# A change to a kernel

A Trainium2 kernel in Tile. Each change is traced through the code before it is run; then its result is given, and at the end why.

## The inputs

From the reference program:

~~~python
kernel_name = 'mk_seq_postln_d2_jaxref_r8_9fad40'
~~~

The reference program's inputs, by name, type and shape:

~~~text
L0_attn_x: float32 [32, 256, 128]
L0_attn_Wq: float32 [128, 128]
L0_attn_Wk: float32 [128, 128]
L0_attn_Wv: float32 [128, 128]
L0_attn_Wp: float32 [128, 128]
L0_attn_bp: float32 [128]
L0_attn_rel_embed: float32 [256, 128]
L0_ffn_router_w: float32 [128, 14]
L0_ffn_rms_w: float32 [14, 128]
L0_ffn_w1: float32 [14, 128, 256]
L0_ffn_w2: float32 [14, 256, 128]
L0_ffn_rms_w_s: float32 [2, 128]
L0_ffn_w1_s: float32 [2, 128, 256]
L0_ffn_w2_s: float32 [2, 256, 128]
L1_attn_ln1_g: float32 [128]
L1_attn_ln1_b: float32 [128]
L1_attn_Wk: float32 [128, 128]
L1_attn_Wv: float32 [128, 128]
L1_attn_Wr: float32 [128, 128]
L1_attn_Wo: float32 [128, 128]
L1_attn_time_decay: float32 [128]
L1_attn_time_first: float32 [128]
L1_attn_mix_k: float32 [128]
L1_attn_mix_v: float32 [128]
L1_attn_mix_r: float32 [128]
L1_attn_ln2_g: float32 [128]
L1_attn_ln2_b: float32 [128]
L1_attn_Wfk: float32 [128, 512]
L1_attn_Wfv: float32 [512, 128]
L1_attn_Wfr: float32 [128, 128]
L1_ffn_ln1_w: float32 [128]
L1_ffn_ln1_b: float32 [128]
L1_ffn_in_proj_w: float32 [384, 128]
L1_ffn_in_proj_b: float32 [384]
L1_ffn_out_proj_w: float32 [128, 128]
L1_ffn_out_proj_b: float32 [128]
L1_ffn_ln2_w: float32 [128]
L1_ffn_ln2_b: float32 [128]
L1_ffn_router_w: float32 [8, 128]
L1_ffn_w1: float32 [8, 128, 256]
L1_ffn_w2: float32 [8, 256, 128]
~~~

## The kernel

This version passes the check below. Parts that the changes do not touch are left out, as marked.

~~~python
import math
from contextlib import ExitStack
import concourse.bass as bass
import concourse.tile as tile
from concourse import mybir
from concourse.masks import make_identity
F32 = mybir.dt.float32
AF = mybir.ActivationFunctionType
ALU = mybir.AluOpType
AX = mybir.AxisListType
PSUM = bass.MemoryType.PSUM
P = 128
B, N, D, NH, HD = 32, 256, 128, 16, 8
OCT = 4
OB = 8
NT = 16
QS = 1.0 / math.sqrt(HD)
LN_EPS = 1e-5
def bc(ap, shape):
    return ap.to_broadcast(list(shape))
class Kernel:
    def __init__(self, ctx, tc, ins, out):
        self.ctx, self.tc, self.nc = ctx, tc, tc.nc
        self.ins, self.out = ins, out
        self.turn = 0
        self.cst = ctx.enter_context(tc.tile_pool(name="cst", bufs=1))
        self.small = ctx.enter_context(tc.tile_pool(name="small", bufs=2))
        self.constants()
        self.X = [
            self.cst.tile([P, NT, D], F32, tag=f"X{o}", name=f"X{o}") for o in range(OCT)
        ]
        self.load_x(0)
    def load_x(self, o):
        src = self.ins["L0_attn_x"][OB * o : OB * (o + 1)]
        self.nc.sync.dma_start(out=self.X[o], in_=src.rearrange("b (f p) c -> p (b f) c", p=P))
    def constants(self):
        nc, cst = self.nc, self.cst
        self.ident = cst.tile([P, P], F32, tag="ident", name="ident")
        make_identity(nc, self.ident)
        self.eps = {}
        for key, v in (("ln", LN_EPS), ("rms", 1.1920929e-07)):
            t = cst.tile([P, 1], F32, tag=f"eps_{key}", name=f"eps_{key}")
            nc.gpsimd.memset(t, v)
            self.eps[key] = t
        self.m16 = self.block_mask("m16", 16)
        self.m4 = self.block_mask("m4", 4)
    def block_mask(self, name, n):
# ... lines 48 to 51 left out
        nc.gpsimd.affine_select(
            out=t, in_=t, compare_op=ALU.is_ge, fill=0.0, base=0,
            pattern=[[-w, n]], channel_multiplier=1,
        )
        nc.gpsimd.affine_select(
            out=t, in_=t, compare_op=ALU.is_ge, fill=0.0, base=w - 1,
            pattern=[[w, n]], channel_multiplier=-1,
        )
        return t
    def causal(self, name, w, neg, tmp):
        nc = self.nc
        n = P // w
        m = tmp.tile([P, n, w], F32, tag="causal", name=f"{name}_m")
        nc.gpsimd.memset(m, neg)
        nc.gpsimd.affine_select(
            out=m, in_=m, compare_op=ALU.is_gt, fill=0.0, base=0,
            pattern=[[w, n], [1, w]], channel_multiplier=-1,
        )
        nc.gpsimd.affine_select(
            out=m, in_=m, compare_op=ALU.is_ge, fill=0.0, base=0,
            pattern=[[-w, n], [0, w]], channel_multiplier=1,
        )
        nc.gpsimd.affine_select(
            out=m, in_=m, compare_op=ALU.is_ge, fill=0.0, base=w - 1,
            pattern=[[w, n], [0, w]], channel_multiplier=-1,
        )
        t = self.cst.tile([P, w], F32, tag=name, name=name)
        nc.vector.tensor_reduce(t, m.rearrange("p r j -> p j r"), AX.X, ALU.add)
        return t
    def copy(self, out, in_):
        self.turn += 1
        if self.turn % 2:
            self.nc.scalar.copy(out, in_)
        else:
            self.nc.vector.tensor_copy(out, in_)
    def affine(self, out, in_, scale, bias):
        self.turn += 1
        if self.turn % 2:
            self.nc.scalar.activation(out, in_, AF.Identity, bias=bias, scale=scale)
        else:
            self.nc.vector.tensor_scalar(out, in_, scale, bias, ALU.mult, ALU.add)
    def col(self, name):
        ap = self.ins[name]
# ... lines 95 to 97 left out
    def row(self, name, pool=None):
        t = (pool or self.w).tile([P, D], F32, tag=f"r_{name}", name=f"r_{name}")
        self.nc.sync.dma_start(out=t, in_=self.ins[name].partition_broadcast(P))
        return t
    def mat(self, name, pool=None):
        ap = self.ins[name]
        t = (pool or self.w).tile(list(ap.shape), F32, tag=f"w_{name}", name=f"w_{name}")
        self.nc.sync.dma_start(out=t, in_=ap)
        return t
    def stat(self, tag, shape):
        return self.small.tile([P, *shape], F32, tag=tag, name=tag)
    def inv_std(self, total, eps, n):
        sd = self.stat("sd", [n])
        self.nc.scalar.activation(sd, total, AF.Sqrt, bias=self.eps[eps], scale=1.0 / D)
        r = self.stat("rstd", [n])
        self.nc.vector.reciprocal(r, sd)
        return r
    def square_sum(self, x, sq, n):
        self.nc.scalar.activation(sq, x, AF.Square)
        v = self.stat("vsum", [n])
        self.nc.vector.tensor_reduce(v, sq, AX.X, ALU.add)
        return v
    def normalize(self, out, x, sq, n):
        nc = self.nc
        shape = [P, n, D]
        s = self.stat("lnsum", [n])
        nc.vector.tensor_reduce(s, x, AX.X, ALU.add)
        m = self.stat("lnmean", [n])
        nc.vector.tensor_scalar(m, s, 1.0 / D, None, ALU.mult)
        nc.gpsimd.tensor_sub(out, x, bc(m.unsqueeze(2), shape))
        r = self.inv_std(self.square_sum(out, sq, n), "ln", n)
        nc.vector.tensor_tensor(out, out, bc(r.unsqueeze(2), shape), ALU.mult)
    def transposes(self, pool, tag, src, take):
        n = src.shape[1]
        for t0 in range(0, n, 4):
            k = min(4, n - t0)
            ps = pool.tile([P, 4, P], F32, tag=tag, name=f"tr_{tag}")
            for t in range(k):
                self.nc.tensor.transpose(ps[:, t, :], src[:, t0 + t, :], self.ident)
            take(t0, ps[:, :k, :])
    def softmax_small(self, out, logits, n, e):
        nc = self.nc
        shape = [P, n, e]
        m = self.stat("smm", [n])
        nc.vector.tensor_reduce(m, logits, AX.X, ALU.max)
        nc.vector.tensor_tensor(out, logits, bc(m.unsqueeze(2), shape), ALU.subtract)
        nc.scalar.activation(out, out, AF.Exp)
        s = self.stat("sms", [n])
        nc.vector.tensor_reduce(s, out, AX.X, ALU.add)
        r = self.stat("smr", [n])
        nc.vector.reciprocal(r, s)
        nc.vector.tensor_tensor(out, out, bc(r.unsqueeze(2), shape), ALU.mult)
    def top2(self, probs, irev, n, e):
        nc = self.nc
        shape = [P, n, e]
        ir = bc(irev.unsqueeze(1), shape)
        def first_max(p, tag):
            m = self.stat("t2m", [n])
            nc.vector.tensor_reduce(m, p, AX.X, ALU.max)
            c = self.stat("t2c", [n, e])
            nc.vector.tensor_tensor(c, p, bc(m.unsqueeze(2), shape), ALU.is_equal)
            nc.vector.tensor_tensor(c, c, ir, ALU.mult)
            f = self.stat("t2f", [n])
            nc.vector.tensor_reduce(f, c, AX.X, ALU.max)
            sel = self.stat(tag, [n, e])
            nc.vector.tensor_tensor(sel, ir, bc(f.unsqueeze(2), shape), ALU.is_equal)
            return sel
        s1 = first_max(probs, "t2s1")
        rest = self.stat("t2r", [n, e])
        nc.vector.scalar_tensor_tensor(rest, s1, -2.0, probs, ALU.mult, ALU.add)
        s2 = first_max(rest, "t2s2")
        nc.vector.tensor_tensor(s1, s1, s2, ALU.add)
        return s1
    def iota_rev(self, e):
        t = self.w.tile([P, e], F32, tag=f"irev{e}", name=f"irev{e}")
        self.nc.gpsimd.iota(
            t, pattern=[[-1, e]], base=e, channel_multiplier=0,
# ... lines 175 to 405 stand in the diff
        w, ins = self.w, self.ins
        self.rms = w.tile([P, 16], F32, tag="rms", name="rms")
        nc.sync.dma_start(out=self.rms[:, 0:14], in_=ins["rmsT"])
        nc.sync.dma_start(out=self.rms[:, 14:16], in_=ins["rmssT"])
        self.router0 = self.mat("L0_ffn_router_w")
        self.r_mats = {
            n: self.mat(f"L1_attn_{n}") for n in ("Wk", "Wv", "Wr", "Wo", "Wfk", "Wfr")
        }
        self.wfv = w.tile([P, 4, D], F32, tag="wfv", name="wfv")
        nc.sync.dma_start(
            out=self.wfv, in_=ins["L1_attn_Wfv"].rearrange("(k p) e -> p k e", p=P)
        )
        self.r_cols = {
            n: self.col(f"L1_attn_{n}")
            for n in (
                "ln1_g", "ln1_b", "ln2_g", "ln2_b", "time_decay", "time_first",
                "mix_k", "mix_v", "mix_r",
            )
        }
        self.f_cols = {n: self.col(f"L1_ffn_{n}") for n in ("ln1_w", "ln1_b", "ln2_w", "ln2_b")}
        self.f_bias = w.tile([P, 3], F32, tag="f_bias", name="f_bias")
        nc.sync.dma_start(
            out=self.f_bias, in_=ins["L1_ffn_in_proj_b"].rearrange("(k p) -> p k", p=P)
        )
        self.in_proj = self.mat("inT")
        self.out_proj = self.mat("outT")
        self.out_bias = self.row("L1_ffn_out_proj_b")
        self.router1 = self.mat("router1T")
    def experts(self, pools, xt, acc, gates, w1, w2, n_gated, n_plain, func):
        nc = self.nc
        ps_h, ps_y, work = pools
        def up(e):
            parts = []
            for c in range(2):
                ps = ps_h.tile([P, 512], F32, tag="h", name="ps_h")
                nc.tensor.matmul(
                    ps, w1[:, e, P * c : P * (c + 1)], xt, start=True, stop=True
                )
                a = work.tile([P, 512], F32, tag="hid", name="hid", bufs=6)
                nc.scalar.activation(a, ps, func)
                parts.append(a)
            return parts
        def down(e, parts):
            y = ps_y.tile([P, 4, D], F32, tag="y", name="ps_y")
            for t in range(4):
                for c in range(2):
                    nc.tensor.matmul(
                        y[:, t, :], parts[c][:, P * t : P * (t + 1)], w2[:, e, c, :],
                        start=(c == 0), stop=(c == 1),
                    )
            if e >= n_gated:
                nc.vector.tensor_tensor(acc, acc, y, ALU.add)
                return
            for t in range(4):
                nc.vector.scalar_tensor_tensor(
                    acc[:, t, :], y[:, t, :], gates[:, t, e : e + 1], acc[:, t, :],
                    ALU.mult, ALU.add,
                )
        last = None
        for e in range(n_gated + n_plain):
            parts = up(e)
            if last is not None:
                down(*last)
            last = (e, parts)
        down(*last)
    def moe0(self):
        nc, tc, ins = self.nc, self.tc, self.ins
        with ExitStack() as ctx:
            wp = ctx.enter_context(tc.tile_pool(name="m_w", bufs=1))
            work = ctx.enter_context(tc.tile_pool(name="m_2", bufs=2))
            ps_t = ctx.enter_context(tc.tile_pool(name="m_t", bufs=2, space=PSUM))
            ps_h = ctx.enter_context(tc.tile_pool(name="m_h", bufs=3, space=PSUM))
            ps_y = ctx.enter_context(tc.tile_pool(name="m_y", bufs=3, space=PSUM))
            w1 = wp.tile([P, 16, 256], F32, tag="w1", name="w1")
            w2 = wp.tile([P, 16, 2, D], F32, tag="w2", name="w2")
            for e in range(16):
                a, b = (
                    (ins["L0_ffn_w1"][e], ins["L0_ffn_w2"][e])
                    if e < 14
                    else (ins["L0_ffn_w1_s"][e - 14], ins["L0_ffn_w2_s"][e - 14])
# ... lines 486 to 490 left out
                nc.gpsimd.tensor_scalar(
                    w1[:, e, :], w1[:, e, :], self.rms[:, e : e + 1], None, ALU.mult
                )
            irev = self.iota_rev(14)
            def route(o):
                x = self.X[o]
                xh = work.tile([P, NT, D], F32, tag="xh", name="xh", bufs=1)
                ms = self.square_sum(x, xh, NT)
                r = self.inv_std(ms, "rms", NT)
                nc.gpsimd.tensor_mul(xh, x, bc(r.unsqueeze(2), [P, NT, D]))
                xt = work.tile([P, NT, P], F32, tag="xt", name="xt", bufs=1)
                xht = work.tile([P, NT, P], F32, tag="xht", name="xht")
                self.transposes(ps_t, "t", x, lambda t0, ps: self.copy(xt[:, t0 : t0 + 4], ps))
                lg = ps_t.tile([P, NT, 14], F32, tag="t", name="ps_lg")
                for t in range(NT):
                    nc.tensor.matmul(lg[:, t, :], xt[:, t, :], self.router0, start=True, stop=True)
                self.transposes(ps_t, "t", xh, lambda t0, ps: self.copy(xht[:, t0 : t0 + 4], ps))
                pr = work.tile([P, NT, 14], F32, tag="pr", name="pr")
                self.softmax_small(pr, lg, NT, 14)
                sel = self.top2(pr, irev, NT, 14)
                nc.vector.tensor_tensor(pr, pr, sel, ALU.mult)
                s = self.stat("gs", [NT])
                nc.vector.tensor_reduce(s, pr, AX.X, ALU.add)
                nc.vector.tensor_scalar(s, s, 1e-9, None, ALU.add)
                rg = self.stat("gr", [NT])
                nc.vector.reciprocal(rg, s)
                nc.vector.tensor_tensor(pr, pr, bc(rg.unsqueeze(2), [P, NT, 14]), ALU.mult)
                return xht, pr
            ahead = route(0)
            for o in range(OCT):
                x = self.X[o]
                xht, pr = ahead
                if o + 1 < OCT:
                    ahead = route(o + 1)
                for t0 in range(0, NT, 4):
                    self.experts(
                        (ps_h, ps_y, work),
                        xht[:, t0 : t0 + 4].rearrange("p t n -> p (t n)"),
                        x[:, t0 : t0 + 4], pr[:, t0 : t0 + 4], w1, w2, 14, 2, AF.Silu,
                    )
                sq = work.tile([P, NT, D], F32, tag="sq", name="sq")
                self.normalize(x, x, sq, NT)
    def rwkv(self):
        nc, tc = self.nc, self.tc
        UB, UT = 4, 8
        with ExitStack() as ctx:
            wp = ctx.enter_context(tc.tile_pool(name="r_w", bufs=1))
            two = ctx.enter_context(tc.tile_pool(name="r_2", bufs=2))
            ps_t = ctx.enter_context(tc.tile_pool(name="r_t", bufs=2, space=PSUM))
            ps_m = ctx.enter_context(tc.tile_pool(name="r_m", bufs=4, space=PSUM))
            ps_o = ctx.enter_context(tc.tile_pool(name="r_o", bufs=2, space=PSUM))
            c, m = self.r_cols, self.r_mats
            mixed = {}
            for n in ("k", "v", "r"):
                mix = c[f"mix_{n}"]
                w = m[f"W{n}"]
                rest = wp.tile([P, 1], F32, tag=f"rest_{n}", name=f"rest_{n}")
                nc.vector.tensor_scalar(rest, mix, -1.0, 1.0, ALU.mult, ALU.add)
                now = wp.tile([P, D], F32, tag=f"now_{n}", name=f"now_{n}")
                before = wp.tile([P, D], F32, tag=f"before_{n}", name=f"before_{n}")
                nc.vector.tensor_scalar(now, w, mix, None, ALU.mult)
                nc.vector.tensor_scalar(before, w, rest, None, ALU.mult)
                mixed[n] = (now, before)
            wfk = wp.tile([P, 4 * D], F32, tag="wfk", name="wfk")
            nc.vector.tensor_scalar(wfk, m["Wfk"], 0.5, None, ALU.mult)
            ed = wp.tile([P, 1], F32, tag="ed", name="ed")
            nc.scalar.activation(ed, c["time_decay"], AF.Exp)
            ew1 = wp.tile([P, 1], F32, tag="ew1", name="ew1")
            nc.scalar.activation(ew1, ed, AF.Exp, scale=-1.0)
            ew = wp.tile([P, N], F32, tag="ew", name="ew")
            nc.vector.tensor_copy(ew, bc(ew1, [P, N]))
            nt = {}
            for n in ("xn", "yn"):
                nt[n] = []
                for i in range(2):
                    t = wp.tile([P, UB, N + 1], F32, tag=f"{n}{i}", name=f"{n}{i}")
                    nc.gpsimd.memset(t[:, :, 0:1], 0.0)
                    nt[n].append(t)
            def normed(i, which, src, g, b):
                h = two.tile([P, UT, D], F32, tag="ln", name="ln_h")
                sq = two.tile([P, UT, D], F32, tag="sq", name="ln_sq")
                self.normalize(h, src, sq, UT)
                out = nt[which][i % 2]
                def put(t0, ps):
                    u = t0 // 2
                    self.affine(
                        out[:, u : u + 2, 1:],
                        ps.rearrange("p (b f) t -> p b (f t)", f=2), g, b,
                    )
# ... lines 580 to 634 left out
            def channel_mix(i, y):
# ... lines 636 to 673 left out
                sq = two.tile([P, UT, D], F32, tag="sq", name="ln_sq2")
# ... lines 675 to 681 left out
    def seq_attention(self):
        nc, tc, ins = self.nc, self.tc, self.ins
        S = 32
        GP = 16
        full = [P, GP, 4, S]
        keep = self.ctx.enter_context(tc.tile_pool(name="keep", bufs=1))
# ... lines 688 to 694 left out
        self.at = [keep.tile([P, P, S], F32, tag=f"at{hf}", name=f"at{hf}") for hf in range(2)]
        with ExitStack() as ctx:
            wp = ctx.enter_context(tc.tile_pool(name="s_w", bufs=1))
            two = ctx.enter_context(tc.tile_pool(name="s_2", bufs=2))
            ps_a = ctx.enter_context(tc.tile_pool(name="s_a", bufs=2, space=PSUM))
            ps_s = ctx.enter_context(tc.tile_pool(name="s_s", bufs=4, space=PSUM))
            ps_v = ctx.enter_context(tc.tile_pool(name="s_v", bufs=2, space=PSUM))
            mask = self.causal("mask32", S, -1e30, wp)
# ... lines 703 to 707 left out
            wv = self.in_proj[:, 2 * P : 3 * P]
            def normed(hf):
                ht = wp.tile([P, P, S], F32, tag="ht", name="ht")
                for o in range(OCT):
                    x = self.X[o].rearrange("p (b f) c -> p b f c", f=2)[:, :, hf, :]
                    h = two.tile([P, OB, D], F32, tag="lnh", name="lnh", bufs=1)
                    sq = two.tile([P, OB, D], F32, tag="lnsq", name="lnsq", bufs=1)
                    self.normalize(h, x, sq, OB)
                    def put(t0, ps, o=o):
                        s0 = OB * o + t0
                        self.affine(
                            ht[:, :, s0 : s0 + 4].rearrange("p n s -> p s n"),
                            ps, c["ln1_w"], c["ln1_b"],
                        )
                    self.transposes(ps_a, "a", h, put)
                return ht
            def project(ht, n0):
                qk = []
                for j in range(2):
                    ps = ps_a.tile([P, GP, S], F32, tag="a", name="ps_qk")
                    nc.tensor.matmul(
                        ps, self.in_proj[:, P * j : P * (j + 1)], ht[:, n0 : n0 + GP, :],
                        start=True, stop=True,
                    )
                    t = two.tile([P, GP, S], F32, tag=f"qk{j}", name=f"qk{j}")
                    nc.scalar.activation(t, ps, AF.Identity, bias=self.f_bias[:, j : j + 1])
                    qk.append(t)
                qt, kt = qk
                qm = two.tile(full, F32, tag="rep", name="qm", bufs=3)
                nc.gpsimd.tensor_mul(
                    qm, bc(qt.unsqueeze(2), full), bc(mq.unsqueeze(1).unsqueeze(3), full)
                )
                hr = two.tile(full, F32, tag="rep", name="hr", bufs=3)
                nc.gpsimd.tensor_copy(hr, bc(ht[:, n0 : n0 + GP, :].unsqueeze(2), full))
                return qm, kt, hr
            def probabilities(qm, kt, hr):
                sc = two.tile([P, 4, GP, S], F32, tag="sc", name="sc")
# ... lines 745 to 779 left out
                rc = two.tile([P, 4 * GP], F32, tag="rc", name="rc")
                nc.vector.reciprocal(rc, sm)
                nc.vector.tensor_tensor(scf, scf, bc(rc.unsqueeze(2), flat), ALU.mult)
                pt = two.tile([P, 4, GP, S], F32, tag="pt", name="pt")
# ... lines 784 to 787 left out
            def attend(hf, n0, pt, vm):
                av = ps_v.tile([P, GP, S], F32, tag="v", name="ps_av")
                for n in range(GP):
                    for hg in range(4):
                        nc.tensor.matmul(
                            av[32 * hg : 32 * hg + 32, n, :], vm[:, n, hg, :, :], pt[:, hg, n, :],
                            start=True, stop=True,
                        )
                nc.scalar.activation(
                    self.at[hf][:, n0 : n0 + GP, :], av, AF.Identity, bias=self.f_bias[:, 2:3]
                )
            for hf in range(2):
                ht = normed(hf)
                ahead, behind = project(ht, 0), None
                for n0 in range(0, P, GP):
                    here = ahead
                    if n0 + GP < P:
                        ahead = project(ht, n0 + GP)
                    here = probabilities(*here)
                    if behind is not None:
                        attend(hf, *behind)
                    behind = (n0, *here)
                attend(hf, *behind)
    def moe1(self):
        nc, tc = self.nc, self.tc
        with ExitStack() as ctx:
            two = ctx.enter_context(tc.tile_pool(name="l_2", bufs=2))
            ps_t = ctx.enter_context(tc.tile_pool(name="l_t", bufs=2, space=PSUM))
            ps_h = ctx.enter_context(tc.tile_pool(name="l_h", bufs=3, space=PSUM))
            ps_y = ctx.enter_context(tc.tile_pool(name="l_y", bufs=3, space=PSUM))
# ... lines 818 to 821 left out
            def route(o, hf):
# ... lines 823 to 834 left out
                sq = two.tile([P, OB, D], F32, tag="lnsq", name="lnsq2")
                self.normalize(h, z, sq, OB)
                h2 = two.tile([P, OB, P], F32, tag="h2", name="h2")
# ... lines 838 to 851 left out
            for i, (o, hf) in enumerate(units):
                z, h2, pr = ahead
# ... lines 854 to 862 left out
                sq = two.tile([P, OB, D], F32, tag="lnsq", name="lnsq3")
# ... lines 864 to 888 left out
def program(arrays, make=build):
    import concourse.bacc as bacc
    nc = bacc.Bacc("TRN2", target_bir_lowering=False, num_devices=1)
    ins = {
# ... lines 893 to 905 left out
~~~

## The check

Each version is built for the chip and then run in the instruction-level simulator with its race detector on. The run must end, and the outputs must be finite and agree with the reference within bounds. A version can fail by a data race, a semaphore race, a deadlock, NaN or inf, wrong values, a read of memory that it has not written, or a refusal by the build. The simulator fills memory that was never written with NaN and refuses most reads of bytes that still belong to an earlier tile. Tile gives a tile its slot at its first write; tiles of one tag take their slots in the order in which the code first writes them, while other ready work may be reordered; a deadlock over slots is found when the kernel is built.

## Change 1, to the kernel above

~~~diff
--- before.py
+++ after.py
@@ -175,231 +175,329 @@
             allow_small_or_imprecise_dtypes=True,
         )
         return t
-    PACKS = ((15, 14, 0), (13, 12, 3), (11, 10, 8), (9, 7, 6, 1), (5, 4, 2))
+    SPANS = ((15, 13, 1), (14, 12, 2, 0), (11, 9, 7), (10, 8, 6, 4), (5, 3))
     @staticmethod
     def p_off(g):
         return g * P if g < 8 else 8 * P + (g - 8) * 2 * P
     def rel_attention(self):
         nc, tc = self.nc, self.tc
+        U = OCT * NH
         with ExitStack() as ctx:
             wp = ctx.enter_context(tc.tile_pool(name="a_w", bufs=1))
             one = ctx.enter_context(tc.tile_pool(name="a_1", bufs=1))
             two = ctx.enter_context(tc.tile_pool(name="a_2", bufs=2))
-            ps_sc = ctx.enter_context(tc.tile_pool(name="a_sc", bufs=2, space=PSUM))
+            hbm = ctx.enter_context(
+                tc.tile_pool(name="a_d", bufs=2, space=bass.MemoryType.DRAM)
+            )
+            ps_sc = ctx.enter_context(tc.tile_pool(name="a_sc", bufs=1, space=PSUM))
             ps_g = ctx.enter_context(tc.tile_pool(name="a_g", bufs=2, space=PSUM))
             ps_av = ctx.enter_context(tc.tile_pool(name="a_av", bufs=1, space=PSUM))
+            ident = self.ident
+            wq, wk, wv, wo = (self.mat(n, wp) for n in ("WqT", "WkT", "WvT", "WpT"))
+            bp = self.row("L0_attn_bp", wp)
+            mask = wp.tile([P, N], F32, tag="mask", name="mask")
+            nc.gpsimd.memset(mask, 0.0)
             with tc.tile_pool(name="a_ld", bufs=1) as ld:
-                wq = self.mat("WqT", ld)
-                wk = self.mat("WkT", ld)
-                wqr = wp.tile([P, NH, 16, HD], F32, tag="wqr", name="wqr")
-                nc.vector.tensor_copy(
-                    wqr,
-                    bc(wq.rearrange("c (h d) -> c h d", d=HD).unsqueeze(2), [P, NH, 16, HD]),
-                )
-                wkp = wp.tile([P, NH // 2, 184], F32, tag="wkp", name="wkp")
-                nc.gpsimd.memset(wkp, 0.0)
-                wk4 = wk.rearrange("c (hp h2 d) -> c hp h2 d", h2=2, d=HD)
-                for h2 in range(2):
-                    nc.vector.tensor_copy(
-                        wkp[:, :, 56 + 64 * h2 : 64 + 64 * h2], wk4[:, :, h2, :]
-                    )
-                mask = self.causal("mask16", 16, -1e9 / QS, ld)
-            mb = wp.tile([P, OB], F32, tag="mb", name="mb")
-            nc.vector.tensor_tensor(mb, self.m16[:, 0:8], self.m16[:, 8:16], ALU.add)
-            wv = self.mat("WvT", wp)
-            bp = self.row("L0_attn_bp", wp)
-            wpp = wp.tile([P, 4, D], F32, tag="wpp", name="wpp")
-            nc.gpsimd.memset(wpp, 0.0)
-            src = self.ins["WpT"].rearrange("(hg h4 d) e -> h4 d hg e", h4=4, d=HD)
-            for h4 in range(4):
-                nc.sync.dma_start(out=wpp[32 * h4 : 32 * h4 + HD], in_=src[h4])
-            es = wp.tile([P, NH, N], F32, tag="es", name="es")
+                half = ld.tile([P, 2, OB, OB, 16], F32, tag="half", name="half")
+                nc.gpsimd.memset(half, 0.0)
+                nc.gpsimd.affine_select(
+                    out=half, in_=half, compare_op=ALU.is_ge, fill=-1e9 / QS, base=0,
+                    pattern=[[-56, 2], [-8, OB], [0, OB], [-1, 16]], channel_multiplier=1,
+                )
+                nc.gpsimd.affine_select(
+                    out=half, in_=half, compare_op=ALU.is_ge, fill=0.0, base=0,
+                    pattern=[[-64, 2], [-8, OB], [0, OB], [0, 16]], channel_multiplier=1,
+                )
+                nc.gpsimd.affine_select(
+                    out=half, in_=half, compare_op=ALU.is_ge, fill=0.0, base=7,
+                    pattern=[[64, 2], [8, OB], [0, OB], [0, 16]], channel_multiplier=-1,
+                )
+                nc.vector.tensor_reduce(
+                    mask[:, N - 16 :],
+                    half[:, :, :, 0, :].rearrange("p f b j -> p j f b"),
+                    AX.XY, ALU.add,
+                )
+            ke = [
+                wp.tile([P, 4, N + 8], F32, tag=f"ke{hg}", name=f"ke{hg}") for hg in range(4)
+            ]
             rel = self.ins["relT"].rearrange("(h d) r -> d h r", d=HD)
-            for i in range(16):
-                nc.scalar.dma_start(
-                    out=es[HD * i : HD * (i + 1)], in_=rel[:, :, 16 - i : 16 - i + N]
-                )
-            pw = 8 * P + 8 * 2 * P
-            pbuf = []
+            for hg in range(4):
+                for i in range(8):
+                    nc.scalar.dma_start(
+                        out=ke[hg][64 + HD * i : 64 + HD * (i + 1)],
+                        in_=rel[:, 4 * hg : 4 * hg + 4, 8 - i : 8 - i + N + 8],
+                    )
+            pbuf, qt, vbuf = [], [], []
             for i in range(2):
-                t = wp.tile([P, pw], F32, tag=f"pbuf{i}", name=f"pbuf{i}")
+                t = wp.tile([P, 2, 8 * N], F32, tag=f"qt{i}", name=f"qt{i}")
+                nc.vector.memset(t, 0.0)
+                qt.append(t)
+                t = wp.tile([P, NT, 9 * NH + 23], F32, tag=f"v{i}", name=f"v{i}")
+                nc.gpsimd.memset(t, 1.0)
+                vbuf.append(t)
+                t = wp.tile([P, 24 * P], F32, tag=f"pbuf{i}", name=f"pbuf{i}")
                 nc.gpsimd.memset(t, 0.0)
                 pbuf.append(t)
             for o in range(1, OCT):
                 self.load_x(o)
-            ident = self.ident
-            wqf = wqr.rearrange("c h r d -> c (h r d)")
+            scratch = {}
             def prepare(o):
-                xt = two.tile([P, OB, N + 1], F32, tag="xt", name="xt")
-                nc.gpsimd.memset(xt[:, :, 0:1], 0.0)
-                def put(t0, ps):
+                x = self.X[o]
+                qd, qpd, kd = (
+                    hbm.tile([P, OB * N], F32, tag=n, name=n) for n in ("qd", "qpd", "kd")
+                )
+                scratch[o] = tuple(
+                    t.rearrange("(h d) (b n) -> d h b n", d=HD, b=OB) for t in (qd, qpd, kd)
+                )
+                xt = one.tile([P, OB, N], F32, tag="xt", name="xt")
+                for t0 in range(0, NT, 4):
+                    ps = ps_g.tile([P, 4, P], F32, tag="g", name="ps_x")
+                    for t in range(4):
+                        nc.tensor.transpose(ps[:, t, :], x[:, t0 + t, :], ident)
                     b = t0 // 2
                     self.copy(
-                        xt[:, b : b + 2, 1:],
-                        ps.rearrange("p (b f) t -> p b (f t)", f=2),
-                    )
-                self.transposes(ps_g, "g", self.X[o], put)
-                kt = one.tile([P, NH // 2, N], F32, tag="kt", name="kt")
-                for hp in range(0, NH // 2, 2):
-                    ps = ps_g.tile([P, 2, N], F32, tag="g", name="ps_k")
-                    for u in range(2):
-                        for b in range(OB):
-                            nc.tensor.matmul(
-                                ps[:, u, :],
-                                wkp[:, hp + u, 56 - 8 * b : 184 - 8 * b],
-                                xt[:, b, 1:],
-                                start=(b == 0),
-                                stop=(b == OB - 1),
+                        xt[:, b : b + 2, :], ps.rearrange("p (b f) t -> p b (f t)", f=2)
+                    )
+                    yield
+                for w, dram in ((wq, qd), (wk, kd)):
+                    s = one.tile([P, OB, N], F32, tag="st", name="st", bufs=2)
+                    for b in range(0, OB, 2):
+                        ps = ps_g.tile([P, 2, N], F32, tag="g", name="ps_p")
+                        nc.tensor.matmul(ps, w, xt[:, b : b + 2, :], start=True, stop=True)
+                        if w is wq:
+                            self.copy(
+                                s[:, b : b + 2, :].rearrange("p b (i t) -> p b i t", i=8),
+                                ps.rearrange("p b (t i) -> p b i t", i=8),
                             )
-                    self.copy(kt[:, hp : hp + 2, :], ps)
-                v = one.tile([P, NT, D + 24], F32, tag="v", name="v")
-                nc.gpsimd.memset(v[:, :, D:], 0.0)
+                        else:
+                            self.copy(s[:, b : b + 2, :], ps)
+                        if b + 2 < OB:
+                            yield
+                    nc.sync.dma_start(out=dram, in_=s.rearrange("p b n -> p (b n)"))
+                    if w is wq:
+                        sp = one.tile([P, 8, OB, 32], F32, tag="st", name="sp", bufs=2)
+                        sv = s.rearrange("p b (i t) -> p i b t", i=8)
+                        nc.gpsimd.memset(sp[:, 0, :, 0:1], 0.0)
+                        nc.gpsimd.tensor_copy(sp[:, 0, :, 1:32], sv[:, 7, :, 0:31])
+                        nc.gpsimd.tensor_copy(sp[:, 1:8], sv[:, 0:7])
+                        nc.sync.dma_start(out=qpd, in_=sp.rearrange("p i b t -> p (i b t)"))
+                    yield
+                v = vbuf[o % 2]
                 for t0 in range(0, NT, 4):
                     ps = ps_g.tile([P, 4, D], F32, tag="g", name="ps_v")
                     for t in range(4):
                         b, f = divmod(t0 + t, 2)
                         nc.tensor.matmul(
-                            ps[:, t, :],
-                            xt[:, b, 1 + P * f : 1 + P * (f + 1)],
-                            wv,
-                            start=True,
-                            stop=True,
-                        )
-                    self.copy(v[:, t0 : t0 + 4, 0:D], ps)
-                return xt, kt, v
-            def queries(xt, h, shift, mask_view, tag):
-                parts = []
-                w0 = P * h + (64 if shift else 0)
-                for ck in range(4):
-                    ps = ps_g.tile([P, 4, OB, 16], F32, tag="g", name="ps_q")
-                    cols = xt[:, :, 64 * ck + shift : 64 * ck + shift + 64]
-                    nc.tensor.matmul(
-                        ps, wqf[:, w0 : w0 + P], cols.rearrange("c b (g i) -> c g b i", i=16),
-                        start=True, stop=True,
-                    )
-                    q = one.tile([P, 4, OB, 16], F32, tag=tag, name=tag, bufs=6)
-                    nc.vector.tensor_tensor(q, ps, mask_view, ALU.mult)
-                    parts.append(q.rearrange("p g b i -> p g (b i)"))
-                return parts
-            mask_a = bc(self.m16.unsqueeze(1).unsqueeze(1), [P, 4, OB, 16])
-            mask_b = bc(mb.unsqueeze(1).unsqueeze(3), [P, 4, OB, 16])
-            def scores(h, qa, qb, kt, sums):
-                hp, r0 = h // 2, 64 * (h % 2)
-                prob = pbuf[h % 2]
-                for pack in self.PACKS:
-                    sc = ps_sc.tile([P, 512], F32, tag="sc", name="sc")
-                    nm = two.tile([P, 4], F32, tag="nm", name="nm", bufs=4)
-                    off, spans = 0, []
-                    for g in pack:
+                            ps[:, t, :], xt[:, b, P * f : P * (f + 1)], wv,
+                            start=True, stop=True,
+                        )
+                    self.copy(
+                        v[:, t0 : t0 + 4, 0 : 9 * NH].rearrange("p t (h r) -> p t h r", r=9)[
+                            :, :, :, 0:HD
+                        ],
+                        ps.rearrange("p t (h d) -> p t h d", d=HD),
+                    )
+                    yield
+            def load_queries(o, hp):
+                q, qp, _ = scratch[o]
+                t = qt[hp % 2]
+                hs = slice(2 * hp, 2 * hp + 2)
+                tv = t.rearrange("p h (b i t) -> p h b i t", b=OB, i=8)
+                for r in range(8):
+                    nc.sync.dma_start(
+                        out=t[HD * r : HD * (r + 1), :, N * r : N * (r + 1)], in_=q[:, hs, r, :]
+                    )
+                    for h2 in range(2):
+                        nc.sync.dma_start(
+                            out=tv[64 + HD * r : 64 + HD * (r + 1), h2, :, r, :],
+                            in_=qp[:, 2 * hp + h2, r, :].rearrange("d (b t) -> d b t", t=32),
+                        )
+            def load_keys(o, hg):
+                k = scratch[o][2]
+                for b in range(OB):
+                    nc.sync.dma_start(
+                        out=ke[hg][HD * b : HD * (b + 1), :, 0:N],
+                        in_=k[:, 4 * hg : 4 * hg + 4, b, :],
+                    )
+            class Scores:
+                pass
+            def begin(u):
+                s = Scores()
+                s.o, s.h = divmod(u, NH)
+                s.bank = [
+                    ps_sc.tile([P, 512], F32, tag=f"sc{i}", name=f"sc{i}") for i in range(5)
+                ]
+                s.at, s.seen = {}, set()
+                for i, gs in enumerate(self.SPANS):
+                    off = 0
+                    for g in gs:
+                        s.at[g] = (i, off)
+                        off += 16 * (g + 1)
+                s.nb = two.tile([P, 16], F32, tag="nb", name="nb", bufs=3)
+                s.prob = pbuf[u % 2]
+                return s
+            def term(s, rows, g, f):
+                i, off = s.at[g]
+                w = 16 * (g + 1)
+                t = 2 * g + f
+                r = slice(64 * rows, 64 * rows + 64)
+                lhs = qt[(s.h // 2) % 2][r, s.h % 2].rearrange("p (m t) -> p m t", t=32)[:, :, t]
+                first = 248 - 8 * t if rows else 0
+                rhs = ke[s.h // 4][r, s.h % 4, first : first + w]
+                key = (i, f)
+                done = (rows, g, f)
+                nc.tensor.matmul(
+                    s.bank[i][64 * f : 64 * f + 64, off : off + w], lhs, rhs,
+                    start=key not in s.seen,
+                    stop=(1 - rows, g, f) in s.seen,
+                    skip_group_check=True,
+                )
+                s.seen.add(key)
+                s.seen.add(done)
+            def sweep(s, upper, lower):
+                up = [g for i in upper for g in self.SPANS[i]]
+                lo = [g for i in lower for g in self.SPANS[i]]
+                for k in range(max(len(up), len(lo))):
+                    for f in range(2):
+                        if k < len(up):
+                            term(s, 0, up[k], f)
+                        if k < len(lo):
+                            term(s, 1, lo[k], f)
+            def soften(s, banks):
+                for i in banks:
+                    for g in self.SPANS[i]:
+                        off = s.at[g][1]
                         w = 16 * (g + 1)
-                        spans.append((g, off, w))
-                        out = sc[:, off : off + w]
-                        nc.tensor.matmul(
-                            out, qb[g // 4][r0 : r0 + 64, g % 4, :],
-                            kt[r0 : r0 + 64, hp, 0:w], start=True, stop=False,
-                        )
-                        nc.tensor.matmul(
-                            out, qa[g // 4][:, g % 4, :],
-                            es[:, h, 240 - 16 * g : 256], start=False, stop=False,
-                        )
-                        nc.tensor.matmul(
-                            sc[:, off + w - 16 : off + w], ident, mask,
-                            start=False, stop=True,
-                        )
-                        off += w
-                    for n, (g, at, w) in enumerate(spans):
-                        nc.vector.tensor_reduce(
-                            nm[:, n : n + 1], sc[:, at : at + w], AX.X, ALU.max, negate=True
-                        )
-                    nb = two.tile([P, 4], F32, tag="nb", name="nb", bufs=4)
-                    k = len(spans)
-                    nc.vector.tensor_scalar(nb[:, :k], nm[:, :k], QS, None, ALU.mult)
-                    for n, (g, at, w) in enumerate(spans):
+                        sc = s.bank[i][:, off : off + w]
+                        nb = s.nb[:, g : g + 1]
+                        nc.vector.tensor_tensor_reduce(
+                            out=sc, in0=sc, in1=mask[:, N - w : N], scale=-QS, scalar=3e38,
+                            op0=ALU.add, op1=ALU.min, accum_out=nb,
+                        )
                         nc.scalar.activation(
-                            prob[:, self.p_off(g) : self.p_off(g) + w],
-                            sc[:, at : at + w],
-                            AF.Exp,
-                            bias=nb[:, n : n + 1],
-                            scale=QS,
-                            accum_out=sums[:, g, h % 4 : h % 4 + 1],
-                        )
-            def attend(h, v, av):
-                prob = pbuf[h % 2]
-                pt = two.tile([P, 24, P], F32, tag="pt", name="pt")
-                for s0 in range(0, 24, 4):
-                    ps = ps_g.tile([P, 4, P], F32, tag="g", name="ps_p")
-                    for s in range(4):
-                        g, jb = (s0 + s, 0) if s0 + s < 16 else (s0 + s - 8, 1)
+                            s.prob[:, self.p_off(g) : self.p_off(g) + w], sc, AF.Exp,
+                            bias=nb, scale=-1.0,
+                        )
+            def turn(s, groups):
+                for s0 in groups:
+                    ps = ps_g.tile([P, 4, P], F32, tag="g", name="ps_t")
+                    for k in range(4):
+                        g, jb = (s0 + k, 0) if s0 + k < 16 else (s0 + k - 8, 1)
                         at = self.p_off(g) + P * jb
-                        nc.tensor.transpose(ps[:, s, :], prob[:, at : at + P], ident)
-                    self.copy(pt[:, s0 : s0 + 4, :], ps)
-                ptv = pt.rearrange("p s (b i) -> p s b i", i=16)
-                r = 32 * (h % 4)
-                for b in range(OB):
+                        nc.tensor.transpose(ps[:, k, :], s.prob[:, at : at + P], ident)
+                    self.copy(s.pt[:, s0 : s0 + 4, :], ps)
+            def attend(s):
+                v = vbuf[s.o % 2]
+                ptv = s.pt.rearrange("p s (f b i) -> p (s f) b i", f=2, b=OB)
+                av = ps_av.tile([P, 2, N], F32, tag="av", name="av")
+                for bh in range(2):
                     for f in range(2):
-                        nc.tensor.matmul(
-                            av[r : r + 32, b, P * f :],
-                            v[:, 2 * b + f, HD * h : HD * h + 32],
-                            ptv[:, 16 * f : 16 * f + (16 if f == 0 else 8), b, :],
-                            start=(f == 0),
-                            stop=(f == 1),
-                        )
-            def project(o, hg, av, sums):
-                rs = two.tile([P, 16, 4], F32, tag="rs", name="rs")
-                nc.vector.reciprocal(rs, sums)
-                rb = one.tile([P, 16, 4, 32], F32, tag="scr", name="rb", bufs=2)
-                nc.gpsimd.tensor_copy(rb, bc(rs.unsqueeze(3), [P, 16, 4, 32]))
-                rt = one.tile([P, 16, OB, 16], F32, tag="scr", name="rt", bufs=2)
-                for g0 in range(0, 16, 4):
-                    ps = ps_g.tile([P, 4, OB, 16], F32, tag="g", name="ps_r")
-                    for g in range(4):
-                        nc.tensor.matmul(
-                            ps[:, g], rb[:, g0 + g, :, :], ident, start=True, stop=True
-                        )
-                    self.copy(rt[:, g0 : g0 + 4], ps)
-                ot = one.tile([P, OB, N], F32, tag="ot", name="ot")
-                for b in range(0, OB, 2):
-                    nc.vector.tensor_tensor(
-                        ot[:, b : b + 2].rearrange("p b (g i) -> p b g i", i=16),
-                        av[:, b : b + 2].rearrange("p b (g i) -> p b g i", i=16),
-                        rt[:, :, b : b + 2, :].rearrange("p g b i -> p b g i"),
-                        ALU.mult,
-                    )
+                        for bl in range(4):
+                            b = 4 * bh + bl
+                            nc.tensor.matmul(
+                                av[32 * bl : 32 * bl + 32, bh, P * f :],
+                                v[:, 2 * b + f, 9 * s.h : 9 * s.h + 32],
+                                ptv[:, 32 * f : (32 if f == 0 else 48), b, :],
+                                start=(f == 0), stop=(f == 1),
+                            )
+                s.av = two.tile([P, 4, P], F32, tag="avs", name="avs")
+                self.copy(s.av, av.rearrange("p b (f t) -> p (b f) t", f=2))
+            outs = {}
+            def combine(s):
+                if s.h == 0:
+                    outs[s.o] = two.tile([P, NT, D], F32, tag="o", name="o")
+                ps = ps_g.tile([P, 4, P], F32, tag="g", name="ps_c")
+                for k in range(4):
+                    nc.tensor.transpose(ps[:, k, :], s.av[:, k, :], ident)
+                pv = ps.rearrange("p k (b r) -> p (k b) r", r=32)
+                rc = two.tile([P, NT], F32, tag="rc", name="rc")
+                nc.vector.reciprocal(rc, pv[:, :, HD])
+                nc.vector.tensor_tensor(
+                    outs[s.o][:, :, HD * s.h : HD * (s.h + 1)], pv[:, :, 0:HD],
+                    bc(rc.unsqueeze(2), [P, NT, HD]), ALU.mult,
+                )
+            def project(o):
                 x = self.X[o]
-                for t0 in range(0, NT, 4):
-                    ps = ps_g.tile([P, 4, D], F32, tag="g", name="ps_o")
-                    for t in range(4):
-                        b, f = divmod(t0 + t, 2)
-                        nc.tensor.matmul(
-                            ps[:, t, :], ot[:, b, P * f : P * (f + 1)], wpp[:, hg, :],
-                            start=True, stop=True,
-                        )
-                    nc.vector.tensor_tensor(x[:, t0 : t0 + 4], x[:, t0 : t0 + 4], ps, ALU.add)
-            for o in range(OCT):
-                xt, kt, v = prepare(o)
-                av = behind = None
-                for h in range(NH + 1):
-                    here = None
-                    if h < NH:
-                        if h % 4 == 0:
-                            sums = two.tile([P, 16, 4], F32, tag="sums", name="sums")
-                        if h % 2 == 0:
-                            qb = queries(xt, h, 1, mask_b, "qb")
-                        qa = queries(xt, h, 0, mask_a, "qa")
-                        scores(h, qa, qb, kt, sums)
-                        here = (h, sums)
-                    if behind is not None:
-                        done, its_sums = behind
-                        if done % 4 == 0:
-                            av = ps_av.tile([P, OB, N], F32, tag="av", name="av")
-                        attend(done, v, av)
-                        if done % 4 == 3:
-                            project(o, done // 4, av, its_sums)
-                    behind = here
-                x = self.X[o]
+                xv = x.rearrange("p (a b f) c -> p a f b c", a=2, f=2)
                 nc.gpsimd.tensor_add(x, x, bc(bp.unsqueeze(1), [P, NT, D]))
-                sq = one.tile([P, NT, D], F32, tag="scr", name="sq", bufs=2)
+                for k in range(4):
+                    ps = ps_g.tile([P, 4, P], F32, tag="g", name="ps_o")
+                    for b in range(4):
+                        nc.tensor.transpose(ps[:, b, :], outs[o][:, 4 * k + b, :], ident)
+                    ot = two.tile([P, 4, P], F32, tag="ot", name="ot")
+                    self.copy(ot, ps)
+                    yield
+                    ps = ps_g.tile([P, 4, D], F32, tag="g", name="ps_w")
+                    for b in range(4):
+                        nc.tensor.matmul(ps[:, b, :], ot[:, b, :], wo, start=True, stop=True)
+                    xk = xv[:, k // 2, k % 2]
+                    nc.vector.tensor_tensor(xk, xk, ps, ALU.add)
+                    yield
+                sq = one.tile([P, NT, D], F32, tag="st", name="sq", bufs=2)
                 self.normalize(x, x, sq, NT)
+                yield
+            for _ in prepare(0):
+                pass
+            for hg in range(4):
+                load_keys(0, hg)
+            load_queries(0, 0)
+            load_queries(0, 1)
+            work = []
+            def background(n):
+                while n > 0 and work:
+                    try:
+                        next(work[0])
+                        n -= 1
+                    except StopIteration:
+                        work.pop(0)
+            one_back, two_back = Scores(), None
+            one_back.o, one_back.h, one_back.prob = 0, None, pbuf[1]
+            with tc.manual_schedule(engines={mybir.EngineType.PE}):
+                for u in range(U + 2):
+                    s = begin(u) if u < U else None
+                    prev = one_back
+                    if prev is not None:
+                        prev.pt = one.tile([P, 24, P], F32, tag="pt", name="pt")
+                    groups = [12, 20, 8, 16, 4, 0]
+                    if s is not None:
+                        sweep(s, (0,), (1,))
+                    if prev is not None:
+                        turn(prev, groups[:2])
+                        groups = groups[2:]
+                    if two_back is not None:
+                        combine(two_back)
+                        if two_back.h == NH - 1:
+                            work.append(project(two_back.o))
+                    elif prev is not None:
+                        turn(prev, groups[:1])
+                        groups = groups[1:]
+                    if s is not None:
+                        sweep(s, (1,), (0,))
+                        soften(s, (0, 1))
+                        sweep(s, (2, 4), (3,))
+                    if prev is not None:
+                        turn(prev, groups)
+                    if s is not None:
+                        sweep(s, (3,), (2, 4))
+                        soften(s, (2, 3, 4))
+                    if prev is not None and prev.h is not None:
+                        attend(prev)
+                    else:
+                        prev = None
+                    if s is not None:
+                        if s.h == 1 and s.o + 1 < OCT:
+                            work.append(prepare(s.o + 1))
+                        background(2)
+                        o1, hp = s.o, s.h // 2 + 2
+                        if hp >= NH // 2:
+                            o1, hp = o1 + 1, hp - NH // 2
+                        if s.h % 2 == 1 and o1 < OCT:
+                            load_queries(o1, hp)
+                        if s.o + 1 < OCT and s.h >= 13:
+                            for hg in {13: (0, 1), 14: (2,), 15: (3,)}[s.h]:
+                                load_keys(s.o + 1, hg)
+                    one_back, two_back = s, prev
+                background(1000)
     def load_weights(self):
         nc = self.nc
         self.w = self.ctx.enter_context(self.tc.tile_pool(name="w", bufs=1))
~~~

### Trace

1. The diff, in order.
- `PACKS` becomes `SPANS`: five score banks `sc0`..`sc4`.
- Pools: DRAM pool `a_d` (bufs 2), `a_sc` bufs 1; new `mask` [P,256], temporary `half`.
- - `es`, `wqr`, `wkp`, `wpp` go; `ke[0..3]` [P,4,264] and the `qt`, `vbuf` pairs come.
- `prepare` becomes a generator that sends q, shifted q and k through `qd`, `qpd`, `kd`; tag `st` bufs 2.
- `load_queries`, `load_keys`, `term`, `sweep`, `soften` (`tensor_tensor_reduce`), `turn`, `attend`, `combine`, `project`.
- Main loop over u under `tc.manual_schedule` for PE.

2. PSUM space. `sc0..4` take 5 banks, tag `g` 2, and `av` [P,2,256] fp32 = 2 KiB takes 1: 8 of 8. Span widths: 256+224+32=512, 240+208+48+16=512, 192+160+128=480, 176+144+112+80=512, 96+64=160. Each fits a bank.

3. SBUF space, bytes per partition.
- `cst`: X 32768, ident 512, eps and masks about 200.
- `a_w`: weights 2048, bp 512, mask 1024, ke 4×4224=16896, qt 2×16384=32768, v 2×10688=21376, pbuf 2×12288=24576; sum 99200.
- `a_1`: xt 8192, st 16384, pt 12288; sum 36864.
- `a_2`: nb 192, avs 4096, o 16384, rc 128, ot 4096; sum 24896.
- `small`: the printed tags give about 8.3 KB at bufs 2.
- Total about 202,800. With `half` (8192) on top of all pools, about 211,000, against ≈208 KiB = 212,992 in the Trainium skill, "SBUF — State Buffer". It fits by roughly 2 KB. The lines that call `load_weights` are left out, so pool `w` (about 10 KB) cannot be placed in this sum.

4. Mask. A score row is p = 64f+8b+i, token n = 16g+8f+i. The last two selects keep 0 ≤ p−64f−8b ≤ 7. The first keeps 0 where p−56f−8b−j = i+8f−j ≥ 0, which is causal. One (f,b) survives per p, so the XY sum gives that row. `mask[:, N-w:N]` puts it on the span's last 16 columns; earlier columns hold the memset 0.

5. Query layout. `s[b,i,t]` = q[8t+i]. Column t=2g+f gives token 8t+i, matching step 4. Rows 8r+d of `qt` are filled at `N*r:N*(r+1)`, so column m=8b+i is nonzero only for b=r, against `ke` rows 8b+d from `load_keys`. `sp[i]` = `sv[i-1]` and `sp[0,t]` = `sv[7,t-1]`, so it is q[n−1], with n=0 set by `memset(sp[:, 0, :, 0:1], 0.0)`. The `qp` view labels dims (b,n) over data laid out (i,b,t), so index r selects i=r, and it lands in `tv[...,:, r, :]`. The off-diagonal blocks keep `memset(t, 0.0)`.

6. Does the shift change the relative term? The old code used shift 0 for `qa` and 1 for `qb`, but on an `xt` with a leading zero column, so `qa` was q[n−1] and `qb` q[n]: the same pairing. Old index: 16−i+240−16g+j = 256−n+j. New: 8−i+248−8t+j = 256−n+j. The largest DMA column, 8+263=271, equals the old 16+255. Largest `rhs` end: g=15, f=0 gives 8+256=264, the width of `ke`. Columns 256..263 of rows 0..63 are never written and never read, since rows=0 reads `0:w`, w ≤ 256.

7. Accumulation bits. Per the Trainium skill, "PSUM — Partial Sum Buffer", a start clears bits for the whole bank on the written quadrants, and later writes overwrite where clear. `start=key not in s.seen` with key (i,f) gives one start per bank and partition half; the other spans use disjoint columns and overwrite, and the second term of each span adds. The keys (i,f) and (rows,g,f) differ in length and cannot collide. In `attend`, each quadrant bl runs f=0 (start, 256 columns), then f=1 (adds to 128..255); bh=1's start comes after bh=0 is complete and leaves its data.

8. Do two row tiles write one bank unordered? Before the change, bank `sc` took a K=64 matmul followed by K=128 ones. Now rows=0 is row tile 0..63 and rows=1 is 64..127. The same skill page states that two TensorE writes from different row tiles of one tiling mode into one bank × quadrant collide and need software synchronisation; Tile gives two TensorE instructions queue order only. `sweep(s,(0,),(1,))` writes bank 0 from rows 0 and bank 1 from rows 1, ending with g=1 on bank 0 and g=0 on bank 1. `sweep(s,(1,),(0,))` then writes bank 0 from rows 1, same quadrants and columns. No line adds a semaphore between these sweeps.

9. What stands between them? Full-array fp32 transposes on tag `g` (2 slots): `turn(prev, groups[:2])` uses two tiles, then `combine` or a third `turn` takes a third tile. That third tile needs the slot of one of the first two, so its transposes wait on the copy that read that tile, which waited on completion of transposes issued after the first sweep. "TensorE: Matmul & The Clock Gate" states that matmuls start and complete in program order, so that wait implies the first sweep finished. The dummy `one_back` at u=0 and the `elif` at u=0,1 keep three tiles there. For banks 2..4, `turn(prev, groups)` uses four tiles (three at u=0,1). From one u to the next, `soften` reads every bank and the next first write waits on it. The order holds provided `manual_schedule` keeps PE in code order.

10. The dummy at u=0 transposes `pbuf[1]`, written by `memset(t, 0.0)`. `prob` columns past w stay zero, because p_off(g) and w are fixed per g. Ones columns of `v` come from `memset(t, 1.0)`; the last slice ends at 135+32=167, the width. Row 8 of each quadrant is the sum, which `pv[:, :, HD]` reads; it is at least exp(0)=1.

11. Softmax. sc = −QS(s+mask), nb = min, exp(−sc+nb) = exp(QS·(s−max)). One PSUM tensor input, fp32 write. `ptv` (s f) b i orders tokens as 16g+8f+i; f=1 uses blocks 16..23, g=8..15. `outs` index 4k+bl with k=(bh,f) matches `xv[:, k//2, k%2]`.

12. Loop timing. `load_queries` at odd h refills `qt[hp%2]` after both heads of that buffer are issued. `prepare(o+1)` is queued at h=1, `project(o−1)` ahead of it at that u (combine runs first). Yields: project 9, prepare 4+4+4+4=16. At 2 per u from h=1, `qd`/`qpd` are issued by step 17 (h=9), `kd` by 21 (h=11), v by 25 (h=13). Queries first load at h=13, keys at 13, 14, 15 after each `ke[hg]`'s last head. `vbuf[(o+1)%2]` was last read at h=0. `scratch` is set before use.

13. Slots. `st`: `sq` (project), s, sp, s(k) each need only earlier readers. `pt` (one slot) is written at u after `attend` at u−1. `avs` and `o` alternate two slots. No cycle appears.

14. Weighing. No certain fault was found. The riskiest accesses are the rows=1 matmuls into a bank written by rows=0; the third `ps_g` tile between the sweeps closes them. Next come the thin SBUF margin and the builder's acceptance of `tensor_tensor_reduce`, `skip_group_check` and M=64 outputs at partition 64. The forecast is a pass, with a race or a refusal as the alternatives.

Verdict before the run: it passes the check (chance of passing: 62 in 100).

### Result

The version passed the check.

## Why change 1 passed

A near version failed with a data race:

~~~text
PsumBankConflict: PSUM bank conflict (core 0): PE WRITE(sc1_346) and the earlier PE WRITE(sc1_346) both use PSUM bank 1, partitions 0-31, and nothing orders them: the earlier instruction is PE instruction #53 and engine PE is only synchronized with PE instructions through #32. PSUM collision: two Tensor Engine matmuls from different row tiles (stationary operands at SBUF partitions 64 and 0, tiling mode 64x64) write the same PSUM bank quadrant (partitions 0-63 and 0-63) without ordering. The PE array runs different row tiles of one tiling mode concurrently; on trn2 this is NRT error 1004 (PSUM_COLLISION) at 4 or more fp32 columns per matmul and silently wrong sums at 1-2 columns.
[cut]
~~~

From that version to this one:

~~~diff
--- before.py
+++ after.py
@@ -451,5 +451,6 @@
                     except StopIteration:
                         work.pop(0)
-            one_back = two_back = None
+            one_back, two_back = Scores(), None
+            one_back.o, one_back.h, one_back.prob = 0, None, pbuf[1]
             with tc.manual_schedule(engines={mybir.EngineType.PE}):
                 for u in range(U + 2):
@@ -458,8 +459,17 @@
                     if prev is not None:
                         prev.pt = one.tile([P, 24, P], F32, tag="pt", name="pt")
+                    groups = [12, 20, 8, 16, 4, 0]
                     if s is not None:
                         sweep(s, (0,), (1,))
                     if prev is not None:
-                        turn(prev, (12, 20))
+                        turn(prev, groups[:2])
+                        groups = groups[2:]
+                    if two_back is not None:
+                        combine(two_back)
+                        if two_back.h == NH - 1:
+                            work.append(project(two_back.o))
+                    elif prev is not None:
+                        turn(prev, groups[:1])
+                        groups = groups[1:]
                     if s is not None:
                         sweep(s, (1,), (0,))
@@ -467,14 +477,12 @@
                         sweep(s, (2, 4), (3,))
                     if prev is not None:
-                        turn(prev, (8, 16, 4, 0))
+                        turn(prev, groups)
                     if s is not None:
                         sweep(s, (3,), (2, 4))
                         soften(s, (2, 3, 4))
-                    if prev is not None:
+                    if prev is not None and prev.h is not None:
                         attend(prev)
-                    if two_back is not None:
-                        combine(two_back)
-                        if two_back.h == NH - 1:
-                            work.append(project(two_back.o))
+                    else:
+                        prev = None
                     if s is not None:
                         if s.h == 1 and s.o + 1 < OCT:
~~~

The riskiest place is the pair `sweep(s, (0,), (1,))` and `sweep(s, (1,), (0,))`. The first writes `sc1` from rows 64..127 and the second writes it from rows 0..63, on the same quadrants. The Trainium skill, "PSUM — Partial Sum Buffer", and the message agree on the rule: different row tiles of one tiling mode writing one bank quadrant collide unless software orders them.

In the near version, `one_back = two_back = None` left `prev` empty at u=0, so no PE instruction stood between the sweeps. The message names `sc1` and stationary partitions 64 and 0. `prepare(0)` issues 40 PE instructions and the first sweep 14, so #53 is likely the rows=1, g=0, f=0 term at u=0.

The passing version has the same sweeps. The dummy `one_back` with `prob = pbuf[1]` makes `turn` run at u=0. Then `turn(prev, groups[:2])`, followed by `combine` or `turn(prev, groups[:1])`, takes three tiles of the two-slot tag `g`. The third waits for a copy that waited on transposes issued after the first sweep. The Trainium skill, "TensorE: Matmul & The Clock Gate", states that matmuls complete in program order, so that wait covers the sweep. The near version with only two tiles there, at later u, was not run to a result; nor was the chip.

The trace in hindsight. Steps 8 and 9 decided it, by the real cause. Step 8 followed bank 0; the message names `sc1`, the mirror case. Step 3 is false in "about 8.3 KB": twelve 64-byte tags and four 896-byte tags at bufs 2 give 8,704 bytes, so the total with `half` is about 211,300. Step 3 also rested on left-out lines for pool `w`, and step 9 on a guess that `manual_schedule` keeps PE in code order. The pass settles, for the build and simulator, the space, the slots, the ordering between sweeps, and acceptance of `tensor_tensor_reduce`, `skip_group_check` and the outputs at partition 64.

To carry over. Where matmuls from two row tiles write the same PSUM bank quadrant and their order comes from a slot wait on intervening tiles, count those tiles against the tag's `bufs` on every trip, above all the first trips, where the pipeline's earlier stages are empty.
